# A change to a kernel

A Trainium2 kernel in Tile for eight cores. Each change is traced through the code before it is run; then its result is given, and at the end why.

## The inputs

From the reference program:

~~~python
kernel_name = 'mk_hybrid_d1_jaxref_r8_8d0e67'
~~~

The reference program's inputs, by name, type and shape, before any split over the cores:

~~~text
L0_attn_a_x: bfloat16 [1, 2048, 256]
L0_attn_a_Wq: bfloat16 [256, 256]
L0_attn_a_Wk: bfloat16 [64, 256]
L0_attn_a_Wv: bfloat16 [64, 256]
L0_attn_a_Wo: bfloat16 [256, 256]
L0_attn_a_bo: bfloat16 [256]
L0_attn_a_q_norm_w: bfloat16 [16]
L0_attn_a_k_norm_w: bfloat16 [16]
L0_attn_b_Wa: bfloat16 [256, 256]
L0_attn_b_Wx: bfloat16 [256, 256]
L0_attn_b_ba: bfloat16 [256]
L0_attn_b_bx: bfloat16 [256]
L0_attn_b_Lam: bfloat16 [256]
L0_ffn_gate_weight: bfloat16 [64, 256]
L0_ffn_Wg: bfloat16 [64, 176, 256]
L0_ffn_Wu: bfloat16 [64, 176, 256]
L0_ffn_Wd: bfloat16 [64, 256, 176]
L0_ffn_Sg: bfloat16 [352, 256]
L0_ffn_Su: bfloat16 [352, 256]
L0_ffn_Sd: bfloat16 [256, 352]
~~~

## The kernel

This version passes the check below. Parts that the changes do not touch are left out, as marked.

~~~python
import numpy as np
from concourse import mybir, bass
from concourse.kernels.custom_comms.mesh import tile_mesh_alltoall_device, tile_mesh_allgather_device
F32 = mybir.dt.float32
F16 = mybir.dt.float16
BF = mybir.dt.bfloat16
I16 = mybir.dt.int16
U32 = mybir.dt.uint32
AF = mybir.ActivationFunctionType
ALU = mybir.AluOpType
AX = mybir.AxisListType
ALL = [list(range(8))]
BIG = 30000.0
CHUNKS = ((0, 1), (1, 1), (2, 2), (4, 2), (6, 2))
def input_shard_spec():
    gh = ("core_b", "hbm")
    abh = ("core_a", "core_b", "hbm")
    return {
        "L0_attn_a_Wq": (gh, None),
        "L0_attn_a_Wk": (gh, None),
        "L0_attn_a_Wv": (gh, None),
        "L0_ffn_Wg": (abh, None, None),
        "L0_ffn_Wu": (abh, None, None),
        "L0_ffn_Wd": (abh, None, None),
    }
def _bf(a):
    return np.ascontiguousarray(a).astype(mybir.dt.np(BF))
def _tables():
    T = 2048
# ... lines 30 to 34 left out
    for pid in range(8):
# ... lines 36 to 49 left out
        lt = np.tile((np.arange(8) < pid).astype(np.float32), (128, 1))
# ... lines 51 to 53 left out
def _consts():
    p = np.arange(128)
    tri = (p[:, None] < p[None, :]).astype(np.float32)
    ones = np.ones((128, 128), np.float32)
# ... lines 58 to 65 left out
    io = np.tile(np.repeat(np.concatenate([np.arange(16), np.arange(6)]), 8).astype(np.float32), (128, 1))
# ... lines 67 to 72 left out
    ebase = np.tile(eb, (128, 1))
    f = np.concatenate([np.repeat(tok.reshape(128, 16), 8, axis=1), io, dm, ebase, np.eye(128)], axis=1).astype(np.float32)
    return _bf(np.eye(128)), _bf(np.concatenate([tri, ones, sh1, sh2], axis=1)), f
def kernel(tc, ins, outs):
    nc = tc.nc
    V, A, G, PE = nc.vector, nc.scalar, nc.gpsimd, nc.tensor
# ... lines 79 to 89 left out
    ENG = mybir.EngineType
    st = contextlib.ExitStack()
    with st:
        cp = st.enter_context(tc.tile_pool(name="cp", bufs=1))
        wn = st.enter_context(tc.tile_pool(name="wn", bufs=1))
        wp = st.enter_context(tc.tile_pool(name="wp", bufs=2))
        dr = st.enter_context(tc.tile_pool(name="dr", bufs=1, space=bass.MemoryType.DRAM))
        s = pid // 4
        x3 = x[0].rearrange("(j r i two) c -> two r i j c", r=2, i=64, two=2)
        xsb = cp.tile([128, 16, 256], BF, name="xsb")
        xsv = xsb[:].rearrange("p (j r) c -> p r j c", r=2)
        wqkv = cp.tile([96, 256], BF, name="wqkv")
        idb = cp.tile([128, 128], BF, name="idb")
# ... lines 103 to 110 left out
        tb = cp.tile([128, 400], F32, name="tb")
        nc.gpsimd.dma_start(out=tb[:], in_=t_core[bass.ds(pid, 1)].rearrange("o p c -> (o p) c"))
        nw = cp.tile([128, 32], BF, name="nw")
        nc.gpsimd.dma_start(out=nw[:, 0:16], in_=ins["L0_attn_a_q_norm_w"].rearrange("(o c) -> o c", o=1).broadcast_to([128, 16]))
        nc.gpsimd.dma_start(out=nw[:, 16:32], in_=ins["L0_attn_a_k_norm_w"].rearrange("(o c) -> o c", o=1).broadcast_to([128, 16]))
        cb = cp.tile([128, 512], BF, name="cb")
        nc.gpsimd.dma_start(out=cb[:], in_=t_cb[:, :])
        mbT = cp.tile([128, 2, 128], BF, name="mbT")
        nc.gpsimd.dma_start(out=mbT[:].rearrange("p r c -> p (r c)"), in_=t_mask[bass.ds(pid, 1)].rearrange("o p c -> (o p) c"))
        cs = cp.tile([128, 520], F32, name="cs")
        xres = cp.tile([128, 2, 256], BF, name="xres")
        o = 0
        def cut(n):
            nonlocal o
            r = cs[:, o : o + n]
            o += n
            return r
        tok_f, io_f, dmk, amk, ebase, idf = cut(128), cut(176), cut(8), cut(16), cut(64), cut(128)
        tri, ones, sh1, sh2 = (cb[:, 128 * i : 128 * i + 128] for i in range(4))
        cosk, sink = tb[:, 0:128].rearrange("p (b f) -> p b f", f=8), tb[:, 128:256].rearrange("p (b f) -> p b f", f=8)
        cosq, sinq = tb[:, 256:320].rearrange("p (b f) -> p b f", f=8), tb[:, 320:384].rearrange("p (b f) -> p b f", f=8)
        ltd, gte = tb[:, 384:392], tb[:, 392:400]
        eps = cp.tile([128, 4], F32, name="eps")
        G.memset(eps[:, 0:1], 1e-5)
        G.memset(eps[:, 1:2], 0.25)
        nid = cp.tile([128, 128], BF, name="nid")
        G.tensor_scalar(out=nid[:], in0=idb[:], scalar1=-4096.0, scalar2=None, op0=ALU.mult)
        nat = st.enter_context(tc.tile_pool(name="nat", bufs=1))
        ogn = nat.tile([128, 3, 2, 256], BF, name="ogn")
        gwn = nat.tile([64, 256], BF, name="gwn")
        sgn = nat.tile([88, 2, 4, 256], BF, name="sgn")
        sdn = nat.tile([128, 2, 352], BF, name="sdn")
        gun = nat.tile([88, 2, 8, 2, 256], BF, name="gun")
        dn = nat.tile([128, 8, 2, 176], BF, name="dn")
        vecs = wn.tile([128, 8], BF, name="vecs")
        bo = wn.tile([128, 256], BF, name="bo")
        guT = wn.tile([128, 8, 2, 2, 2, 88], BF, name="guT")
        dT = wn.tile([88, 8, 2, 256], BF, name="dT")
        sgT = wn.tile([128, 2, 2, 4, 88], BF, name="sgT")
        sdT = wn.tile([88, 4, 256], BF, name="sdT")
        oT = wn.tile([128, 3, 2, 256], BF, name="oT")
        gwT = wn.tile([128, 2, 2, 64], BF, name="gwT")
        gws = nat.tile([64, 2, 256], BF, name="gws")
        gwm = nat.tile([64, 1], F32, name="gwm")
        tokt = cp.tile([128, 128], F16, name="tokt")
        tokh = tokt[:].rearrange("p (t e) -> p t e", e=8)
        iot = cp.tile([128, 176], I16, name="iot")
        dmh = cp.tile([128, 8], F16, name="dmh")
# ... lines 159 to 187 left out
        vf = cp.tile([128, 6], F32, name="vf")
        ysb = cp.tile([128, 8, 64], F32, name="ysb")
        t0 = cp.tile([128, 2], F32, name="lt0")
        t1 = cp.tile([128, 2], F32, name="lt1")
        with tc.tile_pool(name="ap", bufs=1) as ap, tc.tile_pool(name="as", bufs=2) as asb:
            KT = ap.tile([128, 16, 128], BF, name="KT")
            QT = ap.tile([128, 2, 8, 128], BF, name="QT")
            vv = ap.tile([128, 16, 33], BF, name="vv")
            with tc.tile_pool(name="psP", bufs=8, space=bass.MemoryType.PSUM) as psP:
                def pps():
                    return psP.tile([128, 512], F32, name="p", tag="p")
                pvz = ap.tile([128, 396], BF, name="pvz")
                G.memset(pvz[:], 0.0)
                G.memset(vv[:, :, 16:17], 1.0)
                kaug = ap.tile([128, 16, 64], BF, name="kaug")
                qaug = ap.tile([128, 8, 2, 2, 64], BF, name="qaug")
                G.memset(kaug[:, :, 48:64], 0.0)
                G.memset(qaug[:, :, :, :, 48:64].rearrange("p j a b c -> p (j a b) c"), 0.0)
                def tables(n, cos_, sin_, wofs, nm):
                    w = nw[:, wofs : wofs + 16].rearrange("p (u f) -> p u f", u=2).unsqueeze(1).to_broadcast([128, n, 2, 8])
                    r = []
                    for k, tr in ((0, cos_), (1, sin_)):
                        t = ap.tile([128, n, 16], F32, name=f"{nm}tab{k}")
                        G.tensor_tensor(out=t[:].rearrange("p n (u f) -> p n u f", u=2), in0=tr.unsqueeze(2).to_broadcast([128, n, 2, 8]), in1=w, op=ALU.mult)
                        r.append(t)
                    return r
                rt_q = tables(8, cosq, sinq, 0, "q")
                rt_k = tables(16, cosk, sink, 16, "k")
                wm = ap.tile([96, 2], F32, name="wm")
# ... lines 217 to 220 left out
                wh = ap.tile([96, 2, 256], BF, name="wh")
                V.tensor_scalar(out=wh[:, 0], in0=wqkv[:], scalar1=wm[:, 1:2], scalar2=None, op0=ALU.add)
                V.scalar_tensor_tensor(out=wh[:, 1], in0=wqkv[:], scalar=wm[:, 1:2], in1=wh[:, 0], op0=ALU.add, op1=ALU.subtract)
                wT = ap.tile([128, 2, 2, 96], BF, name="wT")
# ... lines 225 to 230 left out
                xT = ap.tile([128, 2, 8, 2, 128], BF, name="xT")
# ... lines 232 to 256 left out
                q2 = ap.tile([128, 32, 16], F32, name="q2")
                A.activation(out=q2[:].rearrange("p h c -> p (h c)"), in_=pq[:], func=AF.Square)
                kv = ap.tile([128, 16, 32], F32, name="kv")
                A.copy(kv[:].rearrange("p b c -> p (b c)"), pkv[:])
                k2 = ap.tile([128, 16, 16], F32, name="k2")
                G.tensor_tensor(out=k2[:], in0=kv[:, :, 0:16], in1=kv[:, :, 0:16], op=ALU.mult)
                bst = ap.tile([128, 16, 6], F32, name="bst")
# ... lines 264 to 266 left out
                dm_ = ap.tile([128, 16], F32, name="dm_")
                va = ap.tile([128, 16], F32, name="va")
# ... lines 269 to 272 left out
                std = ap.tile([128, 16], F32, name="std")
                A.activation(out=std[:], in_=va[:], func=AF.Sqrt, scale=1.0 / 256)
                stb = ap.tile([128, 16], BF, name="stb")
# ... lines 276 to 280 left out
                sq = ap.tile([128, 48], F32, name="sq")
                rt = ap.tile([128, 48], F32, name="rt")
                den = ap.tile([128, 48], F32, name="den")
# ... lines 284 to 294 left out
                rstd = ap.tile([128, 16], F32, name="rstd")
                V.reciprocal(rstd[:], std[:])
                def rope(E_, src, n, h, cw, sw, rinv, dst, second, lo, nm):
                    bc = lambda t: t[:].unsqueeze(2).to_broadcast([128, n, h, 16])
                    sv = src.rearrange("p n (h c) -> p n h c", h=h)
                    t1 = ap.tile([128, n, h, 16], F32, name=nm + "t1")
                    t2 = ap.tile([128, n, h, 16], F32, name=nm + "t2")
                    ro = ap.tile([128, n, h, 16], F32, name=nm + "ro")
# ... lines 303 to 317 left out
                vn = ap.tile([128, 16, 16], F32, name="vn")
# ... lines 319 to 324 left out
                def kts(k8, pool_tile):
                    ptb = pool_tile[:].bitcast(BF)
                    for i in range(8):
                        for g in range(2):
                            PE.transpose(ptb[64 * g : 64 * g + 64, i * 128 : i * 128 + 128], kaug[:, 8 * k8 + i], idb[:])
                    return lambda eng: eng(KT[:, 8 * k8 : 8 * k8 + 8].rearrange("p b c -> p (b c)"), ptb)
                def qts(hp):
                    ptb = pps()[:].bitcast(BF)
                    for j in range(8):
                        PE.transpose(ptb[:, j * 128 : j * 128 + 128], qaug[:, j, hp].rearrange("p b c -> p (b c)"), idb[:])
                    V.tensor_copy(QT[:, hp].rearrange("p b c -> p (b c)"), ptb)
# ... lines 336 to 339 left out
            with tc.tile_pool(name="psA", bufs=2, space=bass.MemoryType.PSUM) as psA, tc.tile_pool(name="psV", bufs=1, space=bass.MemoryType.PSUM) as psV, \
                    tc.tile_pool(name="psM", bufs=1, space=bass.MemoryType.PSUM) as psM, tc.manual_schedule(engines={ENG.PE, ENG.Activation, ENG.DVE}):
                pv = [psV.tile([128, 396], F32, name=f"pv{i}") for i in range(3)]
# ... lines 343 to 353 left out
                NS = len(strips)
                sS, sT, sP = {}, {}, {}
                def do_qk(i):
                    b, hp, nh, c0, w = strips[i]
                    stl = psA.tile([128, 2, 512], F32, name="st", tag="st")
                    diag = c0 == 64 * b
                    ovs = [stl[:, g, 0 : nh * w].rearrange("p (h c) -> p h c", h=nh) for g in range(2)]
                    for g in range(2):
                        PE.matmul(ovs[g], lhsT=KT[64 * g : 64 * g + 64, b], rhs=QTf[64 * g : 64 * g + 64, hp : hp + nh, c0 : c0 + w], start=True, stop=not diag)
                    if diag:
                        for g in range(2):
                            PE.matmul(ovs[g][:, :, 0:64], lhsT=mbT[64 * g : 64 * g + 64, b % 2, :],
                                      rhs=idb[64 * g : 64 * g + 64, 64 * g : 64 * g + 64].unsqueeze(1).to_broadcast([64, nh, 64]), start=False, stop=True)
                    sS[i] = stl
                def do_tanh(i):
                    w = strips[i][2] * strips[i][4]
                    tt = asb.tile([128, 2, 512], F32, name="tt", tag="tt", bufs=3)
                    A.activation(out=tt[:, :, 0:w], in_=sS.pop(i)[:, :, 0:w], func=AF.Tanh, scale=1.0 / 200)
                    sT[i] = tt
                def do_exp(i):
                    w = strips[i][2] * strips[i][4]
                    pp = asb.tile([128, 1024], F32, name="pp", tag="pp", bufs=4)
                    A.activation(out=pp[:, 0 : 2 * w].rearrange("p (k c) -> p k c", k=2), in_=sT.pop(i)[:, :, 0:w], func=AF.Exp, scale=50.0)
                    pl = asb.tile([128, 1024], BF, name="pl", tag="pl", bufs=3)
                    hv = pp[:].bitcast(BF).rearrange("p (c two) -> p c two", two=2)[:, :, 1]
                    V.tensor_tensor(out=pl[:, 0 : 2 * w], in0=pp[:, 0 : 2 * w], in1=hv[:, 0 : 2 * w], op=ALU.subtract)
                    sP[i] = (hv, pl)
# ... lines 381 to 395 left out
                def finalise(k):
                    j0, nj_ = 3 * k, (3, 3, 2)[k]
                    pj = pv[k][:, 0 : nj_ * 132].rearrange("p (a c) -> p a c", c=33)
                    rc = asb.tile([128, 12], F32, name="rc", tag="rc")
                    yl = asb.tile([128, 12, 16], F32, name="yl", tag="yl")
                    m = nj_ * 4
                    V.reciprocal(rc[:, 0:m], pj[:, :, 16])
                    V.tensor_copy(yl[:, 0:m], pj[:, :, 17:33])
                    V.tensor_tensor(out=yl[:, 0:m], in0=pj[:, :, 0:16], in1=yl[:, 0:m], op=ALU.add)
                    V.tensor_tensor(out=ysb[:, j0 : j0 + nj_].rearrange("p j (h c) -> p (j h) c", h=4), in0=yl[:, 0:m], in1=rc[:, 0:m].unsqueeze(2).to_broadcast([128, m, 16]), op=ALU.mult)
                def do_job(k):
                    items, npart, dst = jobs[k]
                    ptb = psM.tile([128, 512], F32, name="m", tag="m")[:].bitcast(BF)
                    c = 0
                    for a_ in items:
                        n = a_.shape[0]
                        PE.transpose(ptb[0:npart, c : c + n], a_, idb[0:n, 0:n])
                        c += n
                    return lambda: V.tensor_copy(dst, ptb[0:npart, 0:c])
# ... lines 415 to 421 left out
                for i in range(NS):
# ... lines 423 to 437 left out
                    if i == 30:
                        V.tensor_copy(vf[:], vecs[:, 0:6])
                        V.tensor_scalar(out=t1[:], in0=vf[:, 4:6], scalar1=-1.0, scalar2=0.0, op0=ALU.mult, op1=ALU.max)
                        A.activation(out=t0[:], in_=vf[:, 4:6], func=AF.Abs)
                        A.activation(out=t0[:], in_=t0[:], func=AF.Exp, scale=-1.0)
                    if i == 7:
                        V.tensor_copy(tokt[:], tok_f)
# ... lines 445 to 448 left out
                    if i == 20:
                        kt1 = kts(1, psM.tile([128, 512], F32, name="m", tag="m"))
# ... lines 451 to 457 left out
                finalise(2)
                A.activation(out=t0[:], in_=t0[:], func=AF.Ln, bias=1.0)
                A.activation(out=eps[:, 2:3], in_=t0[:, 0:1], func=AF.Sqrt, scale=0.0)
                V.tensor_tensor(out=t0[:], in0=t0[:], in1=t1[:], op=ALU.add)
                V.tensor_scalar(out=t0[:], in0=t0[:], scalar1=-4.0, scalar2=None, op0=ALU.mult)
                V.tensor_scalar(out=vf[:, 0:4], in0=vf[:, 0:4], scalar1=0.5, scalar2=None, op0=ALU.mult)
                assert nj == len(jobs) and evac is None
        psX = st.enter_context(tc.tile_pool(name="psX", bufs=4, space=bass.MemoryType.PSUM))
        psS = st.enter_context(tc.tile_pool(name="psS", bufs=4, space=bass.MemoryType.PSUM))
        st.enter_context(tc.manual_schedule(engines={ENG.PE, ENG.Activation, ENG.DVE}))
        def xps():
            return psX.tile([128, 512], F32, name="x", tag="x")
        def sps_():
            return psS.tile([128, 512], F32, name="s", tag="s")
        yin = cp.tile([128, 2, 256], F32, name="yin")
        tile_mesh_alltoall_device(tc, yin[:].rearrange("p s (g f) -> p (s g) f", g=4), ysb[:], replica_groups=ALL)
        FL = "p a b -> p (a b)"
        one1 = ones[0:1, 0:128]
        px = [sps_() for _ in range(2)]
        po = [sps_() for _ in range(2)]
        for oc in range(2):
            ocs = slice(oc * 128, oc * 128 + 128)
            PE.matmul(px[oc][:, 0:256].rearrange("p (s c) -> p s c", s=2), lhsT=bo[0:1, ocs], rhs=one1.unsqueeze(1).to_broadcast([1, 2, 128]), start=True, stop=False)
            for s_ in range(2):
                PE.matmul(px[oc][:, s_ * 128 : s_ * 128 + 128], lhsT=xres[:, s_, ocs], rhs=idb[:], start=False, stop=False)
        for s_ in range(2):
            PE.matmul(po[s_][:, 0:256], lhsT=one1, rhs=bo[0:1, :], start=True, stop=False)
            PE.matmul(po[s_][:, 0:256], lhsT=idb[:], rhs=xres[:, s_], start=False, stop=False)
        y2 = (wp.tile([128, 2, 2, 128], BF, name="yh"), wp.tile([128, 2, 2, 128], BF, name="yl_"))
        for ck in range(2):
            pt = xps()
            for s_ in range(2):
                PE.transpose(pt[:, s_ * 128 : s_ * 128 + 128], yin[:, s_, ck * 128 : ck * 128 + 128], idf)
# ... lines 491 to 493 left out
        x1T = (cp.tile([128, 2, 2, 128], BF, name="x1Th"), cp.tile([128, 2, 2, 128], BF, name="x1Tl"))
        x1 = cp.tile([128, 2, 256], F32, name="x1")
        for ck, h, oc in ((0, 0, 0), (0, 0, 1), (0, 1, 0), (0, 1, 1), (1, 0, 0), (1, 1, 0), (1, 0, 1), (1, 1, 1)):
            PE.matmul(px[oc][:, 0:256], lhsT=oT[:, 0, ck, oc * 128 : oc * 128 + 128], rhs=y2[h][:, ck].rearrange("p s c -> p (s c)"), start=False, stop=(ck + h == 2))
        def po_mm(s_):
            for ck in range(2):
                for h in range(2):
                    PE.matmul(po[s_][:, 0:256], lhsT=y2[h][:, ck, s_], rhs=oT[:, 0, ck], start=False, stop=(ck + h == 2))
        po_mm(0)
        for oc in range(2):
# ... lines 504 to 506 left out
        class Norm:
            def __init__(self, xi, pool, nm, out, rout):
                self.xi, self.out, self.r = xi, out, rout
                self.bs = pool.tile([128, 6], F32, name=nm + "bs")
                self.m2 = pool.tile([128, 2], F32, name=nm + "mv")
            def stats(self):
                V.bn_stats(out=self.bs[:], in_=self.xi)
                V.bn_aggr(out=self.m2[:], in_=self.bs[:])
                A.activation(out=self.r, in_=self.m2[:, 1:2], func=AF.Sqrt, bias=eps[:, 0:1])
            def apply(self):
                V.reciprocal(self.r, self.r)
                V.tensor_scalar(out=self.out, in0=self.xi, scalar1=self.m2[:, 0:1], scalar2=self.r, op0=ALU.subtract, op1=ALU.mult)
        def moe(xi, gT, natural, precise, L, mp, sink, mid):
            rdt = F32 if precise else BF
            W = 2 if precise else 1
            pg = xps()
            for s_ in range(2):
                n = 0
                for ck in range(2):
                    for t, hl in ((0, 0), (0, 1), (1, 0)):
                        PE.matmul(pg[:, s_ * 64 : s_ * 64 + 64], lhsT=gT[t](ck, s_), rhs=gwT[:, ck, hl], start=(n == 0), stop=(n == 5))
                        n += 1
            xl = mp.tile([128, 2, 256], F32, name=L + "xl")
            rs = mp.tile([128, 2], F32, name=L + "rs")
            nrm = [Norm(xi[:, s_], mp, f"{L}n{s_}", xl[:, s_], rs[:, s_ : s_ + 1]) for s_ in range(2)]
            natural()
            lgp = pg[:, 0:128].rearrange("p (s g e) -> p s g e", s=2, g=8)
            gm = mp.tile([128, 2, 8], F32, name=L + "gm")
            g8 = mp.tile([128, 2, 8], F32, name=L + "g8")
            gk = mp.tile([128, 2, 8], F32, name=L + "gk")
            ml = mp.tile([128, 2, 8, 8], F32, name=L + "ml")
            t8 = mp.tile([128, 2, 8], F32, name=L + "t8")
            mks = mp.tile([128, 8, 24], BF, name=L + "mks")
            mkv = mks[:, :, 0:16].rearrange("p d (s e) -> p s d e", s=2)
            V.tensor_reduce(out=gm[:], in_=lgp, axis=AX.X, op=ALU.max)
            for s_ in range(2):
                V.max(out=g8[:, s_], in_=gm[:, s_])
            V.tensor_tensor(out=gk[:], in0=gm[:], in1=g8[:, :, 2:3].to_broadcast([128, 2, 8]), op=ALU.is_lt)
            V.scalar_tensor_tensor(out=ml[:], in0=gk[:].unsqueeze(3).to_broadcast([128, 2, 8, 8]), scalar=-1e30, in1=lgp, op0=ALU.mult, op1=ALU.add)
            for s_ in range(2):
                V.max(out=t8[:, s_], in_=ml[:, s_].rearrange("p g e -> p (g e)"))
            V.tensor_tensor(out=mkv, in0=ml[:], in1=t8[:, :, 5:6].unsqueeze(3).to_broadcast([128, 2, 8, 8]), op=ALU.is_ge)
            V.tensor_tensor(out=mks[:, :, 16:24], in0=mks[:, :, 0:8], in1=mks[:, :, 8:16], op=ALU.add)
            ms = mp.tile([128, 8, 8], BF, name=L + "ms")
            G.tensor_copy(ms[:], mks[:, :, 16:24])
            lg = mp.tile([128, 2, 64], F32, name=L + "lg")
            A.copy(lg[:].rearrange("p s e -> p (s e)"), pg[:, 0:128])
            for n_ in nrm:
                n_.stats()
# ... lines 556 to 558 left out
            if not precise:
                xr = mp.tile([128, 2, 256], BF, name=L + "xr")
                for s_ in range(2):
                    A.copy(xr[:, s_], xl[:, s_])
            mE = mp.tile([128, 8, 24], BF, name=L + "mE")
            mA = mp.tile([128, 8, 64], BF, name=L + "mA")
            xd = dr.tile([2048, 256], rdt, name=L + "xd")
            with tc.collective(replica_groups=ALL, shared_outs=[mE[:], mA[:], xd[:]], sems=4) as cc:
                r0, r1, *r2 = cc.sems
                i0 = cc.remote_dma_broadcast_einops(mE[:], mks[:], remote_sem=r0, rearrange="R p S f -> S p R f")
                i1 = cc.remote_dma_broadcast_einops(mA[:], ms[:].rearrange("p d e -> p (d e)"), remote_sem=r1, repeat="R p f -> S p R f")
                xdv = xd[:].rearrange("(R p s) c -> s p R c", p=128, s=2)
                i2 = [cc.remote_dma_broadcast_einops(xdv[s_], xr[:, s_], remote_sem=r2[s_], repeat="R p f -> S p R f") for s_ in range(2)]
                cc.wait_inc(r0, i0, acquire=[mE[:]])
                cc.wait_inc(r1, i1, acquire=[mA[:]])
                for s_ in range(2):
                    cc.wait_inc(r2[s_], i2[s_], acquire=[xdv[s_]])
            xs = [mp.tile([128, 2, 256], BF, name=f"{L}xs{h}") for h in range(W)]
            hs = mp.tile([88, 4, 256], F32, name=L + "hs")
            hsh = [mp.tile([88, 4, 256], BF, name=f"{L}hsh{h}") for h in range(W)]
            acc = mp.tile([128, 2, 256], F32, name=L + "acc")
            sps = {}
            def sh_rows():
                pt = xps()
                pvx = pt[:] if precise else pt[:].bitcast(BF)[:, 0:512]
                for ck in range(2):
                    for s_ in range(2):
                        c = (ck * 2 + s_) * 128
                        PE.transpose(pvx[:, c : c + 128], xr[:, s_, ck * 128 : ck * 128 + 128], idf if precise else idb[:])
                A.copy(xs[0][:].rearrange(FL), pvx)
                sps["x"] = pvx
            def sh_rows_lo():
                pvx = sps.pop("x")
                if precise:
                    V.tensor_tensor(out=xs[1][:].rearrange(FL), in0=pvx, in1=xs[0][:].rearrange(FL), op=ALU.subtract)
            def sh_up(k):
                sps[k] = sps_()
                for i in range(2):
                    n = 0
                    for ck in range(2):
                        for t in xs:
                            PE.matmul(sps[k][0:88, i * 256 : i * 256 + 256], lhsT=sgT[:, ck, i, k], rhs=t[:, ck], start=(n == 0), stop=(n == 2 * W - 1))
                            n += 1
                A.activation(out=hs[:, k], in_=sps[k][0:88, 0:256], func=AF.Silu)
            def sh_mul(k):
                p = sps.pop(k)
                if precise:
                    V.tensor_tensor(out=hs[:, k], in0=p[0:88, 256:512], in1=hs[:, k], op=ALU.mult)
                    A.copy(hsh[0][:, k], hs[:, k])
                else:
                    V.tensor_tensor(out=hsh[0][:, k], in0=p[0:88, 256:512], in1=hs[:, k], op=ALU.mult)
            def sh_lo(k):
                if precise:
                    V.tensor_tensor(out=hsh[1][:, k], in0=hs[:, k], in1=hsh[0][:, k], op=ALU.subtract)
            def sh_down(s_):
                pso = xps()
                n = 0
                for k in range(4):
                    for t in hsh:
                        PE.matmul(pso[:, 0:256], lhsT=t[:, k, s_ * 128 : s_ * 128 + 128], rhs=sdT[:, k], start=(n == 0), stop=(n == 4 * W - 1))
                        n += 1
                V.tensor_tensor(out=acc[:, s_], in0=pso[:, 0:256], in1=xi[:, s_], op=ALU.add)
            pp_ = xps()
            pos = pp_[:, 0:144].rearrange("p (s d e) -> p s d e", s=2, d=9)
            msE = mE[:, :, 16:24]
            PE.matmul(pos[:, :, 0:8], lhsT=tri, rhs=msE.unsqueeze(1).to_broadcast([128, 2, 8, 8]), start=True, stop=False, skip_group_check=True)
            for d in range(8):
                PE.matmul(pos[:, :, d + 1 : 9], lhsT=ones, rhs=msE[:, d].unsqueeze(1).unsqueeze(1).to_broadcast([128, 2, 8 - d, 8]), start=False, stop=False, skip_group_check=True)
            PE.matmul(pos[:, 1, 0:8], lhsT=idb[:], rhs=mE[:, :, 0:8], start=False, stop=False, skip_group_check=True)
            PE.matmul(pos[:, 0, 0:8], lhsT=nid[:], rhs=mE[:, :, 0:8], start=False, stop=False, skip_group_check=True)
            PE.matmul(pos[:, 1, 0:8], lhsT=nid[:], rhs=mE[:, :, 8:16], start=False, stop=True, skip_group_check=True)
            sh_rows()
            c1 = mp.tile([128, 8], F32, name=L + "c1")
            w_ = mp.tile([128, 2, 8, 8], F32, name=L + "w_")
            la = mp.tile([128, 2, 8, 8], F32, name=L + "la")
            z_ = mp.tile([128, 2, 8, 8], F32, name=L + "z_")
            V.tensor_scalar(out=c1[:], in0=pos[:, 0, 8], scalar1=-4097.0, scalar2=None, op0=ALU.add)
            V.tensor_scalar(out=w_[:], in0=pos[:, :, 0:8], scalar1=4096.0, scalar2=None, op0=ALU.add)
            V.tensor_tensor(out=la[:], in0=pos[:, :, 0:8], in1=c1[:].unsqueeze(1).unsqueeze(1).to_broadcast([128, 2, 8, 8]), op=ALU.is_equal)
            V.scalar_tensor_tensor(out=z_[:], in0=w_[:], scalar=95.0, in1=w_[:], op0=ALU.is_ge, op1=ALU.add)
            V.tensor_scalar(out=la[:], in0=la[:], scalar1=-16384.0, scalar2=16479.0, op0=ALU.mult, op1=ALU.add)
            ci = mp.tile([128, 16, 8], I16, name=L + "ci")
            ai = mp.tile([128, 16, 8], I16, name=L + "ai")
            bi = mp.tile([128, 16, 8], I16, name=L + "bi")
            V.tensor_tensor(out=ci[:], in0=z_[:].rearrange("p s d e -> p (s d) e"), in1=la[:].rearrange("p s d e -> p (s d) e"), op=ALU.min)
            V.tensor_scalar(out=bi[:], in0=ci[:], scalar1=4, scalar2=None, op0=ALU.logical_shift_right)
            V.tensor_scalar(out=ai[:], in0=ci[:], scalar1=15, scalar2=None, op0=ALU.bitwise_and)
            sh_rows_lo()
            oA = mp.tile([128, 16, 16, 8], F16, name=L + "oA")
            oB = mp.tile([128, 16, 6, 8], F16, name=L + "oB")
            V.tensor_tensor(out=oB[:], in0=bi[:].unsqueeze(2).to_broadcast([128, 16, 6, 8]), in1=io6.unsqueeze(1).to_broadcast([128, 16, 6, 8]), op=ALU.is_equal)
            V.tensor_tensor(out=oA[:, 0:8], in0=ai[:, 0:8].unsqueeze(2).to_broadcast([128, 8, 16, 8]), in1=io16.unsqueeze(1).to_broadcast([128, 8, 16, 8]), op=ALU.is_equal)
            V.tensor_tensor(out=oB[:], in0=oB[:], in1=tokh.unsqueeze(2).to_broadcast([128, 16, 6, 8]), op=ALU.mult)
            V.tensor_tensor(out=oA[:, 8:16], in0=ai[:, 8:16].unsqueeze(2).to_broadcast([128, 8, 16, 8]), in1=io16.unsqueeze(1).to_broadcast([128, 8, 16, 8]), op=ALU.is_equal)
            sh_up(0)
            pi = xps()
            for t in range(16):
                PE.matmul(pi[:, 0:48], lhsT=oA[:, t].rearrange("p a e -> p (a e)"), rhs=oB[:, t].rearrange("p b e -> p (b e)"), start=(t == 0), stop=(t == 15))
            im = mp.tile([128, 6, 8], F32, name=L + "im")
            V.tensor_tensor(out=im[:], in0=pi[:, 0:48].rearrange("p (b e) -> p b e", e=8), in1=dmk.unsqueeze(1).to_broadcast([128, 6, 8]), op=ALU.mult)
            ir = mp.tile([128, 6], F32, name=L + "ir")
            V.tensor_reduce(out=ir[:], in_=im[:], axis=AX.X, op=ALU.add)
            iq = mp.tile([128, 6, 16], F16, name=L + "iq")
            V.tensor_tensor(out=iq[:], in0=ir[:].unsqueeze(2).to_broadcast([128, 6, 16]), in1=amk.unsqueeze(1).to_broadcast([128, 6, 16]), op=ALU.mult)
            pz = xps()
            PE.matmul(pz[0:96, 0:8], lhsT=iq[:].rearrange("p b a -> p (b a)"), rhs=dmh[:], start=True, stop=True)
            ix = mp.tile([96, 8], U32, name=L + "ix")
            V.tensor_copy(ix[:], pz[0:96, 0:8])
            xg = [mp.tile([96, 256], rdt, name=f"{L}xg{e}") for e in range(8)]
            for e in range(8):
                nc.gpsimd.indirect_dma_start(out=xg[e][:], out_offset=None, in_=xd[:], in_offset=bass.IndirectOffsetOnAxis(ap=ix[:, e : e + 1], axis=0))
            for k in range(1, 3):
                sh_up(k)
            od = dr.tile([6144, 256], rdt, name=L + "od")
            xeT = [mp.tile([128, 8, 2, 96], BF, name=f"{L}xe{h}") for h in range(W)]
            def rows(e):
                pt = xps()
                pvx = pt[:, 0:192] if precise else pt[:].bitcast(BF)[:, 0:192]
                for ck in range(2):
                    PE.transpose(pvx[:, ck * 96 : ck * 96 + 96], xg[e][:, ck * 128 : ck * 128 + 128], (idf if precise else idb[:])[0:96, 0:96])
                A.copy(xeT[0][:, e].rearrange(FL), pvx)
                if precise:
                    V.tensor_tensor(out=xeT[1][:, e].rearrange(FL), in0=pvx, in1=xeT[0][:, e].rearrange(FL), op=ALU.subtract)
            def up(e):
                pgu = xps()
                for i in range(2):
                    for k in range(2):
                        c = (i * 2 + k) * 96
                        n = 0
                        for ck in range(2):
                            for t in xeT:
                                PE.matmul(pgu[0:88, c : c + 96], lhsT=guT[:, e, ck, i, k], rhs=t[:, e, ck], start=(n == 0), stop=(n == 2 * W - 1))
                                n += 1
                hf = wp.tile([88, 192], F32, name=L + "hf", tag="hf", bufs=3)
                A.activation(out=hf[:], in_=pgu[0:88, 0:192], func=AF.Silu)
                hh = wp.tile([88, 192], BF, name=L + "hh", tag="hh", bufs=3)
                if not precise:
                    V.tensor_tensor(out=hh[:], in0=pgu[0:88, 192:384], in1=hf[:], op=ALU.mult)
                    return [hh]
                hl = wp.tile([88, 192], BF, name=L + "hl", tag="hl", bufs=3)
                V.tensor_tensor(out=hf[:], in0=pgu[0:88, 192:384], in1=hf[:], op=ALU.mult)
                V.tensor_copy(hh[:], hf[:])
                V.tensor_tensor(out=hl[:], in0=hf[:], in1=hh[:], op=ALU.subtract)
                return [hh, hl]
            with tc.collective(replica_groups=ALL, shared_outs=[od[:]], sems=len(CHUNKS)) as cc:
                incs = []
                rows(0)
                hts = {0: up(0)}
                rows(1)
                for ch, (e0, ne) in enumerate(CHUNKS):
                    oe = mp.tile([96, ne, 256], rdt, name=f"{L}oe{ch}")
                    for e in range(e0, e0 + ne):
                        if e < 6:
                            rows(e + 2)
                        if e < 7:
                            hts[e + 1] = up(e + 1)
                        pd = xps()
                        n = 0
                        for k in range(2):
                            for t in hts[e]:
                                PE.matmul(pd[0:96, 0:256], lhsT=t[:, k * 96 : k * 96 + 96], rhs=dT[:, e, k], start=(n == 0), stop=(n == 2 * W - 1))
                                n += 1
                        A.copy(oe[:, e - e0], pd[0:96, 0:256])
                    odv = od[768 * e0 : 768 * (e0 + ne)].rearrange("(R e p) c -> p R e c", R=8, e=ne)
                    incs.append(cc.remote_dma_broadcast_einops(odv, oe[:], remote_sem=cc.sems[ch], repeat="R p e c -> S p R e c"))
                for ch, (e0, ne) in enumerate(CHUNKS):
                    cc.wait_inc(cc.sems[ch], incs[ch], acquire=[od[768 * e0 : 768 * (e0 + ne)]])
            cm = mp.tile([128, 8, 64], BF, name=L + "cm")
            V.tensor_tensor(out=cm[:], in0=mA[:], in1=ltd.unsqueeze(2).to_broadcast([128, 8, 64]), op=ALU.mult)
            sh_up(3)
            pc = xps()
            PE.matmul(pc[:, 0:64], lhsT=tri, rhs=ms[:].rearrange("p d e -> p (d e)"), start=True, stop=False)
            for d in range(8):
                PE.matmul(pc[:, 0:64], lhsT=ones, rhs=cm[:, d], start=False, stop=(d == 7))
            for k in range(4):
                sh_mul(k)
                sh_lo(k)
            sh_down(0)
            sh_down(1)
            pr = mp.tile([128, 2, 64], F32, name=L + "pr")
            V.tensor_copy(pr[:, 0], pc[:, 0:64])
            V.tensor_tensor(out=pr[:, 1].rearrange("p (d e) -> p d e", d=8), in0=pc[:, 0:64].rearrange("p (d e) -> p d e", d=8), in1=mks[:, :, 0:8], op=ALU.add)
            V.tensor_scalar(out=pr[:], in0=pr[:], scalar1=95.0, scalar2=None, op0=ALU.min)
            V.tensor_tensor(out=pr[:], in0=pr[:], in1=ebase.unsqueeze(1).to_broadcast([128, 2, 64]), op=ALU.add)
            V.tensor_tensor(out=pr[:].rearrange("p s (d e) -> p s d e", d=8), in0=pr[:].rearrange("p s (d e) -> p s d e", d=8), in1=mkv, op=ALU.mult)
            r8 = mp.tile([128, 2, 8], F32, name=L + "r8")
            for s_ in range(2):
                V.max(out=r8[:, s_], in_=pr[:, s_])
            rw = mp.tile([128, 2, 6], U32, name=L + "rw")
            V.tensor_scalar(out=rw[:], in0=r8[:, :, 0:6], scalar1=-1.0, scalar2=None, op0=ALU.add)
            nm_ = mp.tile([128, 2], F32, name=L + "nm")
            V.scalar_tensor_tensor(out=nm_[:], in0=g8[:, :, 0], scalar=-1.0, in1=rs[:], op0=ALU.mult, op1=ALU.mult)
            ex = mp.tile([128, 2, 64], F32, name=L + "ex")
            es = mp.tile([128, 2], F32, name=L + "es")
            for s_ in range(2):
                A.activation(out=ex[:, s_], in_=lg[:, s_], func=AF.Exp, scale=rs[:, s_ : s_ + 1], bias=nm_[:, s_ : s_ + 1], accum_out=es[:, s_ : s_ + 1])
            A.activation(out=eps[:, 2:3], in_=es[:, 0:1], func=AF.Sqrt)
            oh = mp.tile([128, 2, 6, 64], F32, name=L + "oh")
            wk = mp.tile([128, 2, 6], F32, name=L + "wk")
            for s_ in range(2):
                V.tensor_tensor(out=oh[:, s_], in0=pr[:, s_].unsqueeze(1).to_broadcast([128, 6, 64]), in1=r8[:, s_, 0:6].unsqueeze(2).to_broadcast([128, 6, 64]), op=ALU.is_equal)
                V.tensor_tensor(out=oh[:, s_], in0=oh[:, s_], in1=ex[:, s_].unsqueeze(1).to_broadcast([128, 6, 64]), op=ALU.mult)
            V.tensor_reduce(out=wk[:], in_=oh[:], axis=AX.X, op=ALU.add)
            V.reciprocal(es[:], es[:])
            V.tensor_tensor(out=wk[:], in0=wk[:], in1=es[:].unsqueeze(2).to_broadcast([128, 2, 6]), op=ALU.mult)
            cgs = {}
            for s_ in range(2):
                for k in range(6):
                    cgs[s_, k] = mp.tile([128, 256], rdt, name=f"{L}cg{k}{s_}")
                    nc.gpsimd.indirect_dma_start(out=cgs[s_, k][:], out_offset=None, in_=od[:], in_offset=bass.IndirectOffsetOnAxis(ap=rw[:, s_, k : k + 1], axis=0))
            for s_ in range(2):
                for k in range(6):
                    dst = sink[:, s_] if k == 5 else acc[:, s_]
                    V.scalar_tensor_tensor(out=dst, in0=cgs[s_, k][:], scalar=wk[:, s_, k : k + 1], in1=acc[:, s_], op0=ALU.mult, op1=ALU.add)
                    if s_ == 1 and k < len(mid):
                        mid[k]()
        x2t = cp.tile([128, 2, 256], F32, name="x2t")
        x3t = cp.tile([128, 2, 256], F32, name="x3t")
        x4 = cp.tile([128, 2, 256], BF, name="x4")
        lp = st.enter_context(tc.tile_pool(name="lr", bufs=1))
        xl = lp.tile([128, 2, 256], F32, name="Lxl")
        rs = lp.tile([128, 2], F32, name="Lrs")
        xTf = lp.tile([128, 2, 128, 2], F32, name="LxTf")
        x2T = lp.tile([128, 2, 128, 2], F32, name="x2T")
        xTs = (lp.tile([128, 2, 2, 128], BF, name="LxTh"), lp.tile([128, 2, 2, 128], BF, name="LxTl"))
        TM = "p a b c -> p a (b c)"
        nrm = [Norm(x2t[:, s_], lp, f"L{s_}", xl[:, s_], rs[:, s_ : s_ + 1]) for s_ in range(2)]
        pgl = []
        def lr_raw(s_):
            pt = xps()
            for ck in range(2):
                PE.transpose(pt[:, ck * 128 : ck * 128 + 128], x2t[:, s_, ck * 128 : ck * 128 + 128], idf)
            A.copy(x2T[:, :, :, s_], pt[:, 0:256].rearrange("p (a b) -> p a b", a=2))
        def lr_rows(s_):
            pt = xps()
            for ck in range(2):
                PE.transpose(pt[:, ck * 128 : ck * 128 + 128], xl[:, s_, ck * 128 : ck * 128 + 128], idf)
            pv2 = pt[:, 0:256].rearrange("p (a b) -> p a b", a=2)
            A.copy(xTs[0][:, :, s_], pv2)
            V.tensor_tensor(out=xTs[1][:, :, s_], in0=pv2, in1=xTs[0][:, :, s_], op=ALU.subtract)
            A.copy(xTf[:, :, :, s_], pv2)
        def lr_gate(s_):
            if not pgl:
                pgl.extend(sps_() for _ in range(4))
            for oc in range(2):
                for i in range(2):
                    n = 0
                    for ck in range(2):
                        for t in xTs:
                            PE.matmul(pgl[oc * 2 + i][:, s_ * 128 : s_ * 128 + 128], lhsT=oT[:, 1 + i, ck, oc * 128 : oc * 128 + 128], rhs=t[:, ck, s_], start=(n == 0), stop=(n == 3))
                            n += 1
        mid = [nrm[0].stats, nrm[0].apply, lambda: lr_rows(0), lambda: lr_raw(0), lambda: lr_gate(0)]
        def natural1():
            po_mm(1)
            for s_ in range(2):
                A.copy(x1[:, s_], po[s_][:, 0:256])
        with tc.tile_pool(name="m1", bufs=1) as mp:
            moe(x1, [lambda ck, s_, t=t: t[:, ck, s_] for t in x1T], natural1, True, "A", mp, x2t, mid)
        x3T = (cp.tile([128, 2, 256], BF, name="x3Th"), cp.tile([128, 2, 256], BF, name="x3Tl"))
        nrm[1].stats()
        A.activation(out=eps[:, 3:4], in_=eps[:, 0:1], func=AF.Tanh)
        nrm[1].apply()
        lr_rows(1)
        lr_gate(1)
        lr_raw(1)
        ga = lp.tile([128, 2, 2, 256], F32, name="ga")
        aa = lp.tile([128, 2, 256], F32, name="aa")
        a2 = lp.tile([128, 2, 256], F32, name="a2")
        uu = lp.tile([128, 2, 256], F32, name="uu")
        ha = lp.tile([128, 4, 256], F32, name="ha")
        z = lp.tile([128, 256], F32, name="zz")
        G.memset(z[:], 0.0)
        def tanh_gate(oc, i):
            A.activation(out=ga[:, oc, i].rearrange("p (b c) -> p c b", c=2), in_=pgl[oc * 2 + i][:, 0:256].rearrange("p (c b) -> p c b", c=2), func=AF.Tanh, scale=0.5, bias=vf[:, 2 * i + oc : 2 * i + oc + 1])
        for oc in range(2):
            tanh_gate(oc, 0)
            A.activation(out=aa[:, oc], in_=ga[:, oc, 0], func=AF.Exp, scale=t0[:, oc : oc + 1], bias=t0[:, oc : oc + 1])
        for oc in range(2):
            tanh_gate(oc, 1)
# ... lines 838 to 840 left out
        for oc in range(2):
            A.activation(out=a2[:, oc], in_=a2[:, oc], func=AF.Sqrt, scale=-0.25, bias=eps[:, 1:2])
            V.scalar_tensor_tensor(out=uu[:, oc], in0=ga[:, oc, 1], scalar=1.0, in1=xTf[:].rearrange(TM)[:, oc], op0=ALU.add, op1=ALU.mult)
        for oc in range(2):
            V.tensor_tensor(out=uu[:, oc], in0=uu[:, oc], in1=a2[:, oc], op=ALU.mult)
            V.tensor_tensor_scan(out=ha[:, 2 + oc], data0=aa[:, oc], data1=uu[:, oc], initial=0.0, op0=ALU.mult, op1=ALU.add)
        sd = lp.tile([128, 4], F32, name="sd")
        V.tensor_copy(sd[:], ha[:, :, 255])
        sr = lp.tile([128, 8, 4], F32, name="sr")
        tile_mesh_allgather_device(tc, sr[:], sd[:], "R p f -> S p R f", replica_groups=ALL)
        V.tensor_tensor(out=ha[:, 2:4], in0=ha[:, 2:4], in1=x2T[:].rearrange(TM), op=ALU.add)
        sm = lp.tile([128, 4, 8], F32, name="sm")
        srv = sr[:].rearrange("p r f -> p f r")
        V.tensor_tensor(out=sm[:, 0:2], in0=srv[:, 0:2], in1=gte.unsqueeze(1).to_broadcast([128, 2, 8]), op=ALU.max)
        V.tensor_tensor(out=sm[:, 2:4], in0=srv[:, 2:4], in1=ltd.unsqueeze(1).to_broadcast([128, 2, 8]), op=ALU.mult)
        cr = lp.tile([128, 2, 8], F32, name="cr")
        x3f = lp.tile([128, 2, 256], F32, name="x3f")
# ... lines 858 to 864 left out
        def natural2():
            for s_ in range(2):
                pt = xps()
                for ck in range(2):
                    PE.transpose(pt[:, ck * 128 : ck * 128 + 128], x3f[:, ck].rearrange("p (b c) -> p b c", c=2)[:, :, s_], idf)
                A.copy(x3t[:, s_], pt[:, 0:256])
        with tc.tile_pool(name="m2", bufs=1) as mp:
            moe(x3t, [lambda ck, s_, t=t: t[:, ck].rearrange("p (b c) -> p b c", c=2)[:, :, s_] for t in x3T], natural2, False, "B", mp, x4, [])
        fin = [cp.tile([128, 8, 256], BF, name=f"fin{s_}") for s_ in range(2)]
        ov = out[0].rearrange("(R p s) c -> s p R c", p=128, s=2)
# ... lines 875 to 878 left out
        for s_ in range(2):
# ... lines 880 to 882 left out
~~~

## The check

Each version is built for the chip and then run in the instruction-level simulator with its race detector on. The run must end, and the outputs must be finite and agree with the reference within bounds. A version can fail by a data race, a semaphore race, a deadlock, NaN or inf, wrong values, a read of memory that it has not written, or a refusal by the build. The simulator fills memory that was never written with NaN and refuses most reads of bytes that still belong to an earlier tile. Tile gives a tile its slot at its first write; tiles of one tag take their slots in the order in which the code first writes them, while other ready work may be reordered; a deadlock over slots is found when the kernel is built.

## Change 1, to the kernel above

~~~diff
--- before.py
+++ after.py
@@ -628,6 +628,20 @@
             PE.matmul(pos[:, 0, 0:8], lhsT=nid[:], rhs=mE[:, :, 0:8], start=False, stop=False, skip_group_check=True)
             PE.matmul(pos[:, 1, 0:8], lhsT=nid[:], rhs=mE[:, :, 8:16], start=False, stop=True, skip_group_check=True)
             sh_rows()
+            if precise:
+                sh_up(0)
+            cm = mp.tile([128, 8, 64], BF, name=L + "cm")
+            G.tensor_tensor(out=cm[:], in0=mA[:], in1=ltd.unsqueeze(2).to_broadcast([128, 8, 64]), op=ALU.mult)
+            pc = xps()
+            PE.matmul(pc[:, 0:64], lhsT=tri, rhs=ms[:].rearrange("p d e -> p (d e)"), start=True, stop=False)
+            for d in range(8):
+                PE.matmul(pc[:, 0:64], lhsT=ones, rhs=cm[:, d], start=False, stop=(d == 7))
+            nm_ = mp.tile([128, 2], F32, name=L + "nm")
+            V.scalar_tensor_tensor(out=nm_[:], in0=g8[:, :, 0], scalar=-1.0, in1=rs[:], op0=ALU.mult, op1=ALU.mult)
+            ex = mp.tile([128, 2, 64], F32, name=L + "ex")
+            es = mp.tile([128, 2], F32, name=L + "es")
+            for s_ in range(2):
+                A.activation(out=ex[:, s_], in_=lg[:, s_], func=AF.Exp, scale=rs[:, s_ : s_ + 1], bias=nm_[:, s_ : s_ + 1], accum_out=es[:, s_ : s_ + 1])
             c1 = mp.tile([128, 8], F32, name=L + "c1")
             w_ = mp.tile([128, 2, 8, 8], F32, name=L + "w_")
             la = mp.tile([128, 2, 8, 8], F32, name=L + "la")
@@ -650,7 +664,8 @@
             V.tensor_tensor(out=oA[:, 0:8], in0=ai[:, 0:8].unsqueeze(2).to_broadcast([128, 8, 16, 8]), in1=io16.unsqueeze(1).to_broadcast([128, 8, 16, 8]), op=ALU.is_equal)
             V.tensor_tensor(out=oB[:], in0=oB[:], in1=tokh.unsqueeze(2).to_broadcast([128, 16, 6, 8]), op=ALU.mult)
             V.tensor_tensor(out=oA[:, 8:16], in0=ai[:, 8:16].unsqueeze(2).to_broadcast([128, 8, 16, 8]), in1=io16.unsqueeze(1).to_broadcast([128, 8, 16, 8]), op=ALU.is_equal)
-            sh_up(0)
+            if not precise:
+                sh_up(0)
             pi = xps()
             for t in range(16):
                 PE.matmul(pi[:, 0:48], lhsT=oA[:, t].rearrange("p a e -> p (a e)"), rhs=oB[:, t].rearrange("p b e -> p (b e)"), start=(t == 0), stop=(t == 15))
@@ -669,7 +684,26 @@
                 nc.gpsimd.indirect_dma_start(out=xg[e][:], out_offset=None, in_=xd[:], in_offset=bass.IndirectOffsetOnAxis(ap=ix[:, e : e + 1], axis=0))
             for k in range(1, 3):
                 sh_up(k)
+            pr = mp.tile([128, 2, 64], F32, name=L + "pr")
+            V.tensor_copy(pr[:, 0], pc[:, 0:64])
+            V.tensor_tensor(out=pr[:, 1].rearrange("p (d e) -> p d e", d=8), in0=pc[:, 0:64].rearrange("p (d e) -> p d e", d=8), in1=mks[:, :, 0:8], op=ALU.add)
+            V.tensor_scalar(out=pr[:], in0=pr[:], scalar1=95.0, scalar2=None, op0=ALU.min)
+            V.tensor_tensor(out=pr[:], in0=pr[:], in1=ebase.unsqueeze(1).to_broadcast([128, 2, 64]), op=ALU.add)
+            V.tensor_tensor(out=pr[:].rearrange("p s (d e) -> p s d e", d=8), in0=pr[:].rearrange("p s (d e) -> p s d e", d=8), in1=mkv, op=ALU.mult)
+            r8 = mp.tile([128, 2, 8], F32, name=L + "r8")
+            for s_ in range(2):
+                V.max(out=r8[:, s_], in_=pr[:, s_])
+            rw = mp.tile([128, 2, 6], U32, name=L + "rw")
+            V.tensor_scalar(out=rw[:], in0=r8[:, :, 0:6], scalar1=-1.0, scalar2=None, op0=ALU.add)
+            oh = mp.tile([128, 2, 6, 64], F32, name=L + "oh")
+            wk = mp.tile([128, 2, 6], F32, name=L + "wk")
+            def pick(s_):
+                V.tensor_tensor(out=oh[:, s_], in0=pr[:, s_].unsqueeze(1).to_broadcast([128, 6, 64]), in1=r8[:, s_, 0:6].unsqueeze(2).to_broadcast([128, 6, 64]), op=ALU.is_equal)
+                V.tensor_tensor(out=oh[:, s_], in0=oh[:, s_], in1=ex[:, s_].unsqueeze(1).to_broadcast([128, 6, 64]), op=ALU.mult)
+            if precise:
+                pick(0)
             od = dr.tile([6144, 256], rdt, name=L + "od")
+            pgus, hts = {}, {}
             xeT = [mp.tile([128, 8, 2, 96], BF, name=f"{L}xe{h}") for h in range(W)]
             def rows(e):
                 pt = xps()
@@ -680,7 +714,7 @@
                 if precise:
                     V.tensor_tensor(out=xeT[1][:, e].rearrange(FL), in0=pvx, in1=xeT[0][:, e].rearrange(FL), op=ALU.subtract)
             def up(e):
-                pgu = xps()
+                pgu = pgus[e] = xps()
                 for i in range(2):
                     for k in range(2):
                         c = (i * 2 + k) * 96
@@ -689,29 +723,35 @@
                             for t in xeT:
                                 PE.matmul(pgu[0:88, c : c + 96], lhsT=guT[:, e, ck, i, k], rhs=t[:, e, ck], start=(n == 0), stop=(n == 2 * W - 1))
                                 n += 1
+            def act(e):
+                pgu = pgus.pop(e)
                 hf = wp.tile([88, 192], F32, name=L + "hf", tag="hf", bufs=3)
                 A.activation(out=hf[:], in_=pgu[0:88, 0:192], func=AF.Silu)
                 hh = wp.tile([88, 192], BF, name=L + "hh", tag="hh", bufs=3)
                 if not precise:
                     V.tensor_tensor(out=hh[:], in0=pgu[0:88, 192:384], in1=hf[:], op=ALU.mult)
-                    return [hh]
+                    hts[e] = [hh]
+                    return
                 hl = wp.tile([88, 192], BF, name=L + "hl", tag="hl", bufs=3)
                 V.tensor_tensor(out=hf[:], in0=pgu[0:88, 192:384], in1=hf[:], op=ALU.mult)
                 V.tensor_copy(hh[:], hf[:])
                 V.tensor_tensor(out=hl[:], in0=hf[:], in1=hh[:], op=ALU.subtract)
-                return [hh, hl]
+                hts[e] = [hh, hl]
             with tc.collective(replica_groups=ALL, shared_outs=[od[:]], sems=len(CHUNKS)) as cc:
                 incs = []
                 rows(0)
-                hts = {0: up(0)}
+                up(0)
                 rows(1)
+                act(0)
                 for ch, (e0, ne) in enumerate(CHUNKS):
                     oe = mp.tile([96, ne, 256], rdt, name=f"{L}oe{ch}")
                     for e in range(e0, e0 + ne):
+                        if e < 7:
+                            up(e + 1)
                         if e < 6:
                             rows(e + 2)
                         if e < 7:
-                            hts[e + 1] = up(e + 1)
+                            act(e + 1)
                         pd = xps()
                         n = 0
                         for k in range(2):
@@ -723,44 +763,20 @@
                     incs.append(cc.remote_dma_broadcast_einops(odv, oe[:], remote_sem=cc.sems[ch], repeat="R p e c -> S p R e c"))
                 for ch, (e0, ne) in enumerate(CHUNKS):
                     cc.wait_inc(cc.sems[ch], incs[ch], acquire=[od[768 * e0 : 768 * (e0 + ne)]])
-            cm = mp.tile([128, 8, 64], BF, name=L + "cm")
-            V.tensor_tensor(out=cm[:], in0=mA[:], in1=ltd.unsqueeze(2).to_broadcast([128, 8, 64]), op=ALU.mult)
+            A.activation(out=eps[:, 2:3], in_=eps[:, 0:1], func=AF.Sqrt)
+            if not precise:
+                pick(0)
+            pick(1)
+            V.tensor_reduce(out=wk[:], in_=oh[:], axis=AX.X, op=ALU.add)
+            V.reciprocal(es[:], es[:])
+            V.tensor_tensor(out=wk[:], in0=wk[:], in1=es[:].unsqueeze(2).to_broadcast([128, 2, 6]), op=ALU.mult)
             sh_up(3)
-            pc = xps()
-            PE.matmul(pc[:, 0:64], lhsT=tri, rhs=ms[:].rearrange("p d e -> p (d e)"), start=True, stop=False)
-            for d in range(8):
-                PE.matmul(pc[:, 0:64], lhsT=ones, rhs=cm[:, d], start=False, stop=(d == 7))
             for k in range(4):
                 sh_mul(k)
+            for k in range(4):
                 sh_lo(k)
             sh_down(0)
             sh_down(1)
-            pr = mp.tile([128, 2, 64], F32, name=L + "pr")
-            V.tensor_copy(pr[:, 0], pc[:, 0:64])
-            V.tensor_tensor(out=pr[:, 1].rearrange("p (d e) -> p d e", d=8), in0=pc[:, 0:64].rearrange("p (d e) -> p d e", d=8), in1=mks[:, :, 0:8], op=ALU.add)
-            V.tensor_scalar(out=pr[:], in0=pr[:], scalar1=95.0, scalar2=None, op0=ALU.min)
-            V.tensor_tensor(out=pr[:], in0=pr[:], in1=ebase.unsqueeze(1).to_broadcast([128, 2, 64]), op=ALU.add)
-            V.tensor_tensor(out=pr[:].rearrange("p s (d e) -> p s d e", d=8), in0=pr[:].rearrange("p s (d e) -> p s d e", d=8), in1=mkv, op=ALU.mult)
-            r8 = mp.tile([128, 2, 8], F32, name=L + "r8")
-            for s_ in range(2):
-                V.max(out=r8[:, s_], in_=pr[:, s_])
-            rw = mp.tile([128, 2, 6], U32, name=L + "rw")
-            V.tensor_scalar(out=rw[:], in0=r8[:, :, 0:6], scalar1=-1.0, scalar2=None, op0=ALU.add)
-            nm_ = mp.tile([128, 2], F32, name=L + "nm")
-            V.scalar_tensor_tensor(out=nm_[:], in0=g8[:, :, 0], scalar=-1.0, in1=rs[:], op0=ALU.mult, op1=ALU.mult)
-            ex = mp.tile([128, 2, 64], F32, name=L + "ex")
-            es = mp.tile([128, 2], F32, name=L + "es")
-            for s_ in range(2):
-                A.activation(out=ex[:, s_], in_=lg[:, s_], func=AF.Exp, scale=rs[:, s_ : s_ + 1], bias=nm_[:, s_ : s_ + 1], accum_out=es[:, s_ : s_ + 1])
-            A.activation(out=eps[:, 2:3], in_=es[:, 0:1], func=AF.Sqrt)
-            oh = mp.tile([128, 2, 6, 64], F32, name=L + "oh")
-            wk = mp.tile([128, 2, 6], F32, name=L + "wk")
-            for s_ in range(2):
-                V.tensor_tensor(out=oh[:, s_], in0=pr[:, s_].unsqueeze(1).to_broadcast([128, 6, 64]), in1=r8[:, s_, 0:6].unsqueeze(2).to_broadcast([128, 6, 64]), op=ALU.is_equal)
-                V.tensor_tensor(out=oh[:, s_], in0=oh[:, s_], in1=ex[:, s_].unsqueeze(1).to_broadcast([128, 6, 64]), op=ALU.mult)
-            V.tensor_reduce(out=wk[:], in_=oh[:], axis=AX.X, op=ALU.add)
-            V.reciprocal(es[:], es[:])
-            V.tensor_tensor(out=wk[:], in0=wk[:], in1=es[:].unsqueeze(2).to_broadcast([128, 2, 6]), op=ALU.mult)
             cgs = {}
             for s_ in range(2):
                 for k in range(6):
~~~

### Trace

1. Hunks in order.
 - Hunk 1, after `sh_rows()`: adds `sh_up(0)` under `if precise:`, and moves up `cm` (now on G), `pc` (tag "x"), `nm_`, `ex`, `es` and the two Exp activations.
 - Hunk 2, after `oA[:, 8:16]`: `sh_up(0)` stays only for `not precise`.
 - Hunk 3, after `sh_up(1)` and `sh_up(2)`: moves up `pr`, `r8`, `rw`, `oh`, `wk`; adds `pick`; calls `pick(0)` if precise; adds the dicts `pgus, hts`.
 - Hunks 4 and 5: `up` is split into `up` (matmuls) and `act` (Silu, multiply, split), with `pgus[e]` carrying the PSUM tile.
 - Hunk 6: the expert loop becomes up, rows, act, pd.
 - Hunk 7: the old blocks go; a Sqrt into `eps[:, 2:3]` now reads `eps[:, 0:1]`; `pick` calls, `wk` and `es` finish before `sh_up(3)`; `sh_mul` and `sh_lo` run in separate loops.

2. `sh_up(0)` in hunk 1: which operands does it read, and who has written them? The body has `for ck in range(2): for t in xs: PE.matmul(sps[k][0:88, ...], lhsT=sgT[:, ck, i, k], rhs=t[:, ck], ...)`. `xs = [mp.tile([128, 2, 256], BF, name=f"{L}xs{h}") for h in range(W)]`, and `W = 2 if precise else 1`. The first call is `moe(x1, ..., True, "A", ...)`, so W is 2 and xs holds `Axs0` and `Axs1`. For i = 0 the four matmuls are (ck 0, xs[0]) with start, (ck 0, xs[1]), (ck 1, xs[0]), (ck 1, xs[1]) with stop at n = 3. Then i = 1 repeats them.

3. The writer of xs[0] is `A.copy(xs[0][:].rearrange(FL), pvx)` in `sh_rows()`, called on the line before. That operand is ordered by an ordinary read after write. The writer of xs[1] is in `sh_rows_lo()`: `V.tensor_tensor(out=xs[1][:].rearrange(FL), in0=pvx, in1=xs[0]..., op=ALU.subtract)`. Does any other line write it? Within `moe`, `sh_rows` only stores `sps["x"] = pvx`, and no other printed line of it names xs[1].

4. Was `sh_rows_lo()` moved as well? It stands after `V.tensor_scalar(out=ai[:], ...)`. Hunk 1 ends with its context at `la = mp.tile(...)`; hunk 2 starts near the `oA`/`oB` lines. The first hunk adds 14 lines, and hunk 2's header goes from 650 to 664, also 14, so nothing between was altered. `sh_rows_lo()` therefore keeps its place, after `c1`, `w_`, `la`, `z_`, `ci`, `bi` and `ai`. In the old code `sh_up(0)` followed it; in the new code it precedes it by that whole block.

5. Could the schedule put the subtraction first anyway? Dependencies are drawn from the access history as the code is traced. At the second matmul, `Axs1` has no earlier writer, so there is no read-after-write edge. The later subtraction gets a write-after-read edge on the matmul instead. PE and DVE are also under `tc.manual_schedule(engines={ENG.PE, ENG.Activation, ENG.DVE})`, which fixes only each engine's own order; it is the write-after-read edge that leaves no path for the write to go ahead. So the matmul takes as moving operand a tile that has had no first write, and no slot by that write. Its bytes are either never written, NaN in the simulator, or those of an earlier tile of released space, whose read is refused. The finding is certain on the first MoE.

6. If such bytes were passed on, the result would go into `sps[0]`, then by Silu into `hs[:, 0]` and later into `acc`. NaN or wrong values would be consequences, after the bad read itself.

7. `cm` on G: in0 `mA` is BF in SBUF, in1 `ltd` is a slice of the SBUF tile `tb`, and the output is BF in SBUF. No PSUM operand appears, which the Trainium skill's PSUM page would forbid for GpSimd. `mA` is acquired by `cc.wait_inc(r1, i1, acquire=[mA[:]])` before this place. Legal.

8. Tag "x" with four slots: does `pc`, held longer, block it? `pg` is done after `lg` is copied, before the collective. Live at `pc` are `pp_`, the `sh_rows` tile, and `pc`: three. `pi` is the fourth; `pp_` is freed by `w_`, `la` and `c1`, the `sh_rows` tile by `sh_rows_lo`. `pz` follows, and `pc` is freed by the two `pr` reads before `rows(0)`. None of those releases waits on an allocation that needs the slot it frees.

9. Tag "s": `px` and `po` are consumed before the collective (part of the `px` reading is in lines left out; `po` is read in `natural1`). `sh_up(0..3)` then takes four slots, freed by `sh_mul(0..3)`. `sh_mul` first and `sh_lo` afterwards alters only the order over disjoint k slices. It closes.

10. Early softmax: `nm_` reads `g8` and `rs`, `ex` reads `lg`. The `lg` copy and `stats()` are before the collective; `apply` falls in left-out lines. `pick` reads `pr`, `r8` and `ex`, all traced before it. `es` is inverted once, after the Exp writes. The eps Sqrt reads column 0, set by `G.memset(eps[:, 0:1], 1e-5)`.

11. Expert loop, by trips. Prologue: rows(0), up(0), rows(1), act(0). e = 0: up(1) uses rows(1), then rows(2), act(1), pd with hts[0]. e = 3: up(4) uses rows(4) from e = 2. e = 6: up(7) uses rows(7) from e = 5, then act(7); e = 7 only pd with hts[7]. At most pgu, a rows tile and pd tiles are live, within four slots. `hh` and `hl` need two generations of three. It closes.

12. Space: the moved tiles keep their shapes and no tile is added, so no sum is needed.

13. Weighing: the only fault found is the read of xs[1] by `sh_up(0)` in the precise MoE, ahead of its single writer. It is certain on every schedule and comes before any number is formed from it. The builder may object to the slotless tile in its own way, which printed lines do not settle; the kind of fault is a read of unwritten memory. The forecast is a failure as such a read.

Verdict before the run: it reads memory that it has not written, or goes out of bounds (chance of passing: 3 in 100).

### Result

The version read memory that it had not written, or went out of bounds.

~~~text
concourse.bass_interp.WorkerFailure: Worker process crashed during simulation: 1 (exit code 1), 2 (exit code 1), 3 (exit code 1), 5 (exit code 1), 6 (exit code 1), 7 (exit code 1), 8 (exit code 1)
Worker 1 raised RuntimeError: Attempt to read data for sbuf tensor Axs1_1967 (id: 247) accessed memory that's potentially conflicting with
- kv_357 (line 259, id: 55)
(The other workers' errors are in this exception's `raised`, and on stderr.)
~~~

## Trying a fix

Steps 2 to 5 hold: `Axs1_1967` in worker 1's message is their `xs[1]`; the bytes belonged to `kv_357` (line 259, id 55). The subtraction must precede precise `sh_up(0)`; moving `sh_rows_lo()` up keeps that matmul early.

~~~diff
--- before.py
+++ after.py
@@ -629,4 +629,5 @@
             PE.matmul(pos[:, 1, 0:8], lhsT=nid[:], rhs=mE[:, :, 8:16], start=False, stop=True, skip_group_check=True)
             sh_rows()
+            sh_rows_lo()
             if precise:
                 sh_up(0)
@@ -658,5 +659,4 @@
             V.tensor_scalar(out=bi[:], in0=ci[:], scalar1=4, scalar2=None, op0=ALU.logical_shift_right)
             V.tensor_scalar(out=ai[:], in0=ci[:], scalar1=15, scalar2=None, op0=ALU.bitwise_and)
-            sh_rows_lo()
             oA = mp.tile([128, 16, 16, 8], F16, name=L + "oA")
             oB = mp.tile([128, 16, 6, 8], F16, name=L + "oB")
~~~

Both parts of `xs` now have writers before `sh_up(0)`. DVE waits only for the transposes and the ACT copy, neither of which waits for later DVE work, so no cycle forms. The "x" tile is released earlier and no tile is added. The second MoE only pops the dictionary entry sooner. Remaining risk is a hidden fault in the moved softmax, the early `pc` or the reordered expert loop; their operands and four slots appear sound. Chance of passing: 88 in 100.

The patched version passed the check.

The run confirms that the earlier subtraction cures the fault and that no second fault of the change shows in the check; the patched version was not run on a chip. The whole change is kept, early precise `sh_up(0)` included. On DVE the block from `nm_` and `c1` to `ai` now stands behind the subtraction, which waits for the ACT copy. No other printed place needs the same mend.

## Why change 1 failed

By the check, most reads of bytes that still belong to an earlier tile are refused. Only a write traced before the read gives the read a read-after-write edge. Before the change, `sh_up(0)` stood after `sh_rows_lo()`, so both halves had been written. A chip would be harmed too: by the code, the low half of the shared-expert input would be leftover bytes, multiplied into `hs[:, 0]` and so into `acc` (not run).

The trace in hindsight. Steps 2 to 5 decided it. The result settles step 5's two alternatives, never written or an earlier tile's bytes, for the second.

Step 1 miscounts the diff, which has six hunks and not seven: its "Hunk 6", the expert loop, is the end of hunk 5, and its "Hunk 7" is hunk 6. Nothing later rests on those numbers.

Steps 9 and 10 rested partly on left-out lines (`px` readers, `apply`), and said so; the patched version keeps those parts and passed. The trace named no second fault, and none showed. Step 13's doubt whether the builder objects first is settled: simulation began.

To carry over. When code that reads tiles is moved earlier, check that the writer of every part it reads, such as both the high and the low half here, still precedes it in the code.
